# A change to a kernel

A Trainium2 kernel in raw Bass. Each change is traced through the code before it is run; then its result is given, and at the end why.

## The inputs

From the reference program:

~~~python
kernel_name = 'mk_dlrm_tower_d1_rec_r8_8a80e6'
~~~

The reference program's inputs, by name, type and shape:

~~~text
r_bottom_output: float32 [2048, 128]
ids: int32 [2048, 26]
tbl_0: float32 [12500, 128]
tbl_1: float32 [125000, 128]
tbl_2: float32 [1250, 128]
tbl_3: float32 [12500, 128]
tbl_4: float32 [1250, 128]
tbl_5: float32 [12500, 128]
tbl_6: float32 [12500, 128]
tbl_7: float32 [1250, 128]
tbl_8: float32 [1250, 128]
tbl_9: float32 [1000, 128]
tbl_10: float32 [12500, 128]
tbl_11: float32 [12500, 128]
tbl_12: float32 [1250, 128]
tbl_13: float32 [1250, 128]
tbl_14: float32 [12500, 128]
tbl_15: float32 [1250, 128]
tbl_16: float32 [12500, 128]
tbl_17: float32 [1250, 128]
tbl_18: float32 [1250, 128]
tbl_19: float32 [1250, 128]
tbl_20: float32 [1250, 128]
tbl_21: float32 [1000, 128]
tbl_22: float32 [1000, 128]
tbl_23: float32 [1250, 128]
tbl_24: float32 [1000, 128]
tbl_25: float32 [1250, 128]
W_top1: float32 [479, 512]
b_top1: float32 [512]
W_top2: float32 [512, 256]
b_top2: float32 [256]
W_top3: float32 [256, 1]
~~~

## The kernel

This version passes the check below.

~~~python
import concourse.bass as bass
from concourse import mybir
from contextlib import ExitStack
import numpy as np
P = 128
BATCH = 2048
TABLES = 26
NF = TABLES + 1
TABLE_ROWS = [12500, 125000, 1250, 12500, 1250, 12500, 12500, 1250, 1250, 1000, 12500, 12500, 1250, 1250,
              12500, 1250, 12500, 1250, 1250, 1250, 1250, 1000, 1000, 1250, 1000, 1250]
HOT = [9, 21, 22, 24, 2]
COLD = [t for t in range(TABLES) if t not in HOT]
HP = 125
CUT = [TABLE_ROWS[t] // HP for t in HOT]
PARTS = 2
NHOT, NCOLD = len(HOT), len(COLD)
NR = NCOLD + 1
ORDER = [0] + [t + 1 for t in COLD] + [t + 1 for t in HOT]
ROWS = 4
SBLK = ROWS * P
HALF = SBLK // 2
NSB = BATCH // SBLK
Q = 4
GPR = P // Q
GU = 4
UNITS = GPR // GU
NJ = NF - 1
H1, H2 = 512, 256
CHUNKS = [(1, 16), (16, 22), (22, 27)]
PAIRS = [sum(range(a, b)) for a, b in CHUNKS]
NPAIR = sum(PAIRS)
JGROUPS = [list(range(j, min(j + 4, NF))) for j in range(1, NF, 4)]
FGROUPS = [list(range(f, min(f + 4, NR))) for f in range(0, NR, 4)]
def pair_rows():
    row = {}
    for i in range(NF):
        for j in range(i + 1, NF):
            row[(i, j)] = len(row)
    return [row[tuple(sorted((ORDER[i], ORDER[j])))] for j in range(1, NF) for i in range(j)]
def dlrm_tower(nc, bottom, ids, hot_ids, tables, w1, b1, w2, b2, w3, out):
    F32 = mybir.dt.float32
    F32R = mybir.dt.float32r
    I32 = mybir.dt.int32
    U32 = mybir.dt.uint32
    ALU = mybir.AluOpType
    ACT = mybir.ActivationFunctionType
    with ExitStack() as ctx:
        def sb(name, shape, dt=F32):
            return ctx.enter_context(nc.sbuf_tensor(name, shape, dt))
        def psum(name, shape):
            return ctx.enter_context(nc.psum_tensor(name, shape, F32))
        def sem(name):
            return ctx.enter_context(nc.semaphore(name))
        idx_all = sb("idx_all", [P, NSB, ROWS, NCOLD], U32)
        idx_cur = sb("idx_cur", [P, ROWS, NCOLD], U32)
        rows = sb("rows", [P, ROWS, NR, P])
        hot_hi = [sb(f"hot_hi_{n}", [HP, CUT[n], P], F32R) for n in range(NHOT)]
        hot_lo = [sb(f"hot_lo_{n}", [HP, CUT[n], P], F32R) for n in range(NHOT)]
        hot_idf = sb("hot_idf", [P, NSB, HALF], F32R)
        onehot = sb("onehot", [HP, 2, PARTS, max(CUT) // PARTS, HALF], F32R)
        rowid = {c: sb(f"rowid_{c}", [HP, c]) for c in sorted(set(CUT))}
        embT = sb("embT", [P, 2, P, 32])
        botT = sb("botT", [P, SBLK])
        gram = sb("gram", [P, ROWS * GPR, NJ])
        wide = sb("wide", [P, H1 // P * SBLK])
        zT = sb("zT", [P, len(CHUNKS), SBLK])
        zrow = wide[:, 0:NPAIR * Q].rearrange("p (n q) -> p n q", q=Q)
        h1T = wide[:].rearrange("p (o b) -> p o b", o=H1 // P)
        h2T = zT[:, 0:H2 // P, :]
        yrow = sb("yrow", [1, SBLK])
        w1_sb = sb("w1_sb", [P, len(CHUNKS) + 1, H1])
        w2_sb = sb("w2_sb", [P, H1 // P, H2])
        w3_sb = sb("w3_sb", [P, H2 // P])
        b1_sb = sb("b1_sb", [P, H1 // P])
        b2_sb = sb("b2_sb", [P, H2 // P])
        ident = sb("ident", [P, P])
        identR = sb("identR", [P, P], F32R)
        perm = sb("perm", [P, 32, Q])
        gram_flat = gram[:].rearrange("p g j -> p (g j)")
        narrow, broad = 8 * P, 10 * P
        staging = [gram_flat[0:HP, 0:narrow], gram_flat[0:HP, narrow:2 * narrow], gram_flat[0:HP, 2 * narrow:3 * narrow],
                   wide[0:HP, 0:narrow],
                   gram_flat[0:HP, 0:broad], gram_flat[0:HP, broad:2 * broad], wide[0:HP, 0:broad]][:NHOT]
        stage_after = [0, 0, 0, 0, 2, 3, 4]
        hot_int = zT[:].rearrange("p c b -> p (c b)").bitcast(I32)[0:2 * NHOT, 0:NSB * HALF]
        featP = psum("featP", [P, 2, 4, P])
        gramP = psum("gramP", [P, 2, 512])
        idsP = psum("idsP", [P, 2, 2, HALF])
        postP = psum("postP", [P, 2, 512])
        ids_in = sem("ids_in")
        hot_ids_in = sem("hot_ids_in")
        table_in = [sem(f"table_in_{n}") for n in range(NHOT)]
        weights_in = sem("weights_in")
        hi_ready = sem("hi_ready")
        lo_ready = sem("lo_ready")
        ident_zero = sem("ident_zero")
        ident_ready = sem("ident_ready")
        rowid_ready = sem("rowid_ready")
        idf_zero = sem("idf_zero")
        consts_ready = sem("consts_ready")
        idx_ready = sem("idx_ready")
        gathers_begun = sem("gathers_begun")
        rows_in = [[sem(f"rows_in_{r}_{g}") for g in range(len(FGROUPS))] for r in range(ROWS)]
        bottom_in = [sem(f"bottom_in_{r}") for r in range(ROWS)]
        rows_used = [sem(f"rows_used_{r}") for r in range(ROWS)]
        onehot_ready = sem("onehot_ready")
        onehot_used = sem("onehot_used")
        ids_full = [sem(f"ids_full_{b}") for b in range(2)]
        feat_full = [sem(f"feat_full_{b}") for b in range(2)]
        feat_free = [sem(f"feat_free_{b}") for b in range(2)]
        gram_full = [sem(f"gram_full_{b}") for b in range(2)]
        gram_free = [sem(f"gram_free_{b}") for b in range(2)]
        post_full = [sem(f"post_full_{b}") for b in range(2)]
        post_free = [sem(f"post_free_{b}") for b in range(2)]
        y_stored = sem("y_stored")
        y_free = sem("y_free")
        bottom_t = bottom.rearrange("(t p) d -> t p d", p=P)
        NWEIGHTS = 8
        def order(h, more):
            first, second = 2 * h, 2 * h + 1
            mine, next_ones = [[("rows", r, g) for g in range(len(FGROUPS))] for r in (first, second)]
            uses = [("hot", h, 0)]
            for n in range(1, NHOT):
                uses += [("hot", h, n)] + mine[:1]
                mine = mine[1:]
            uses += mine
            if more:
                uses.append(next_ones.pop(0))
            for u in range(UNITS):
                uses.append(("gram", first, u))
                if more and u >= 2 and next_ones:
                    uses.append(next_ones.pop(0))
            uses += next_ones
            return uses + [("gram", second, u) for u in range(UNITS)]
        FEAT = [x for h in range(2) for x in order(h, True) if x[0] != "gram"]
        HOT_OF = [[("hot", h, n) for n in range(NHOT)] for h in range(2)]
        GRAM = [("gram", r, u) for r in range(ROWS) for u in range(UNITS)]
        IDS = [(h, v) for h in range(2) for v in range((NHOT + 1) // 2)]
        POST = ([("pairs", c) for c in range(len(JGROUPS))] + [("pairsT", c) for c in range(3)]
                + [("hidden1", o) for o in range(H1 // P)] + [("hidden2", o) for o in range(H2 // P)] + [("y", 0)])
        def used(ring, s, item):
            u = ring.index(item)
            return u % 2, s * len(ring[u % 2::2]) + u // 2
        SB_BATCHES = 2 * NHOT * PARTS
        def batch_at(h, n, k):
            return (h * NHOT + n) * PARTS + k
        def onehot_place(h, n):
            return (h * NHOT + n) % 2
        block = ctx.enter_context(nc.Block())
        @block.sync
        def _(sp):
            sp.dma_start(idx_all[:], ids.rearrange("(s r p) f -> p s r f", p=P, r=ROWS)).then_inc(ids_in, 16)
            sp.dma_start(hot_int, hot_ids).then_inc(hot_ids_in, 16)
            for r in range(ROWS):
                sp.dma_start(rows[:, r, 0, :], bottom_t[r]).then_inc(bottom_in[r], 16)
            for n, t in enumerate(HOT):
                if stage_after[n]:
                    sp.wait_ge(lo_ready, stage_after[n])
                sp.dma_start(staging[n], tables[t].rearrange("(p c) d -> p (c d)", p=HP)).then_inc(table_in[n], 16)
            n = 0
            for c, k in enumerate(PAIRS):
                sp.dma_start(w1_sb[0:k, c, :], w1[n:n + k, :]).then_inc(weights_in, 16)
                n += k
            sp.dma_start(w1_sb[:, 3, :], w1[NPAIR:NPAIR + P, :]).then_inc(weights_in, 16)
            sp.dma_start(w2_sb[:], w2.rearrange("(c p) n -> p c n", p=P)).then_inc(weights_in, 16)
            for dst, src in ((w3_sb, w3), (b1_sb, b1), (b2_sb, b2)):
                sp.dma_start(dst[:], src).then_inc(weights_in, 16)
            def store(s):
                b, n = used(POST, s, ("y", 0))
                sp.wait_ge(post_free[b], n + 2)
                where = out[:, bass.ds(s * SBLK, SBLK)]
                sp.dma_start(where, yrow[0:1, :]).then_inc(y_stored, 16)
                sp.wait_ge(y_stored, (s + 1) * 16)
                sp.sem_inc(y_free, 1)
            sp.sem_inc(y_free, 1)
            with sp.Fori(0, NSB - 1) as s:
                for r in range(ROWS):
                    sp.wait_ge(rows_used[r], s + 2)
                    sp.dma_start(rows[:, r, 0, :],
                                 bottom_t[bass.ds((s + 1) * ROWS + r, 1), :, :].rearrange("t p d -> (t p) d")
                                 ).then_inc(bottom_in[r], 16)
                store(s)
            store(NSB - 1)
            sp.wait_ge(y_stored, 16 * NSB)
        @block.gpsimd
        def _(pool):
            nc.gpsimd.memset(ident[:], 0.0).then_inc(ident_zero, 1)
            pool.wait_ge(ident_zero, 1)
            nc.gpsimd.affine_select(out=ident[:], in_=ident[:], compare_op=ALU.not_equal, fill=1.0, base=0,
                                    pattern=[[-1, P]], channel_multiplier=1).then_inc(ident_ready, 1)
            for c in rowid:
                nc.gpsimd.iota(rowid[c][:], [[1, c]], base=0, channel_multiplier=c,
                               allow_small_or_imprecise_dtypes=True).then_inc(rowid_ready, 1)
            pool.wait_ge(ids_in, 16)
            with pool.Fori(0, NSB) as s:
                for r in range(ROWS):
                    pool.wait_ge(rows_used[r], s + 1)
                    nc.gpsimd.tensor_copy(idx_cur[:, r, :],
                                          idx_all[:, bass.ds(s, 1), r, :].rearrange("p s f -> p (s f)")
                                          ).then_inc(idx_ready, 1)
                    pool.wait_ge(idx_ready, s * ROWS + (r + 1))
                    pool.sem_inc(gathers_begun, 1)
                    for k, t in enumerate(COLD):
                        nc.gpsimd.indirect_dma_start(
                            rows[:, r, k + 1, :], None, tables[t],
                            bass.IndirectOffsetOnAxis(ap=idx_cur[:, r, k:k + 1], axis=0),
                        ).then_inc(rows_in[r][(k + 1) // 4], 16)
        def copy(eng, dst, src):
            return nc.vector.tensor_copy(dst, src) if eng is nc.vector else nc.scalar.copy(dst, src)
        def copy_hot(wait, eng, s, h, n):
            b, k = used(FEAT, s, ("hot", h, n))
            wait(feat_full[b], k + 1)
            for tile in range(2):
                last = copy(eng, embT[:, tile, :, NR + n], featP[:, b, tile, :])
            last.then_inc(feat_free[b], 1)
        def copy_rows(wait, eng, s, r, g):
            b, k = used(FEAT, s, ("rows", r, g))
            wait(feat_full[b], k + 1)
            feats = FGROUPS[g]
            if g == 0:
                copy(eng, botT[:, r * P:(r + 1) * P], featP[:, b, 0, :])
            copy(eng, embT[:, r % 2, :, feats[0]:feats[-1] + 1],
                 featP[:, b, 0:len(feats), :].rearrange("p f b -> p b f")).then_inc(feat_free[b], 1)
        def copy_gram(wait, eng, s, r, u):
            b, k = used(GRAM, s, ("gram", r, u))
            wait(gram_full[b], k + 1)
            lo = r * GPR + GU * u
            for q in range(Q):
                last = copy(eng, gram[32 * q:32 * q + 32, lo:lo + GU, :],
                            gramP[32 * q:32 * q + 32, b, 0:GU * Q * NJ].rearrange(
                                "p (g c) -> p g c", g=GU)[:, :, q * NJ:(q + 1) * NJ])
            last.then_inc(gram_free[b], 1)
        def copy_post(wait, eng, s, kind, c):
            b, k = used(POST, s, (kind, c))
            wait(post_full[b], k + 1)
            if kind == "pairs":
                for m, j in enumerate(JGROUPS[c]):
                    at = j * (j - 1) // 2
                    op = copy(eng, zrow[:, at:at + j, :].rearrange("p n q -> p (n q)"),
                              postP[:, b, m * P:m * P + Q * j])
            elif kind == "pairsT":
                n = PAIRS[c]
                op = copy(eng, zT[0:n, c, :].rearrange("p (g q) -> p g q", q=Q),
                          postP[0:n, b, :].rearrange("p (q g) -> p g q", q=Q))
            elif kind == "y":
                wait(y_free, s + 1)
                op = copy(eng, yrow[0:1, :], postP[0:1, b, :])
            else:
                dst = (h1T if kind == "hidden1" else h2T)[:, c, :]
                wait(weights_in, 16 * NWEIGHTS)
                bias = (b1_sb if kind == "hidden1" else b2_sb)[:, c:c + 1]
                if eng is nc.vector:
                    op = nc.vector.tensor_scalar(dst, postP[:, b, :], bias, 0.0, ALU.add, ALU.max)
                else:
                    op = nc.scalar.activation(dst, postP[:, b, :], ACT.Relu, bias=bias)
            op.then_inc(post_free[b], 1)
        def on_vector(item):
            return POST.index(item) % 2 == 0
        @block.vector
        def _(dve):
            wait = dve.wait_ge
            nc.vector.memset(embT[:, :, :, NF:32], 0.0).then_inc(consts_ready, 1)
            nc.vector.memset(hot_idf[:].bitcast(F32), 0.0).then_inc(idf_zero, 1)
            wait(ident_ready, 1)
            nc.vector.tensor_copy(perm[:], ident[:].rearrange("p (q i) -> p i q", q=Q)).then_inc(consts_ready, 1)
            nc.vector.tensor_copy(identR[:], ident[:]).then_inc(consts_ready, 1)
            wait(hot_ids_in, 16)
            wait(idf_zero, 1)
            nc.vector.tensor_copy(hot_idf[0:2 * NHOT, :, :].rearrange("p s b -> p (s b)"),
                                  hot_int).then_inc(consts_ready, 1)
            wait(rowid_ready, len(rowid))
            def split(n):
                wait(hi_ready, n + 1)
                nc.vector.tensor_tensor(hot_lo[n][:].rearrange("p c d -> p (c d)"), staging[n],
                                        hot_hi[n][:].bitcast(F32).rearrange("p c d -> p (c d)"),
                                        ALU.subtract).then_inc(lo_ready, 1)
            def make_onehot(s, h, n):
                b, k = used(IDS, s, (h, n // 2))
                if n % 2 == 0:
                    wait(ids_full[b], k + 1)
                m = CUT[n] // PARTS
                for k in range(PARTS):
                    wait(onehot_used, s * SB_BATCHES + (SB_BATCHES + batch_at(h, n, k) - 2 * PARTS + 1))
                    nc.vector.tensor_tensor(
                        onehot[:, onehot_place(h, n), k, 0:m, :],
                        idsP[0:HP, b, n % 2, :].unsqueeze(1).to_broadcast([HP, m, HALF]),
                        rowid[CUT[n]][:, k * m:(k + 1) * m].unsqueeze(2).to_broadcast([HP, m, HALF]),
                        ALU.is_equal).then_inc(onehot_ready, 1)
            def superblock(s, more):
                for h in range(2):
                    for n in range(2, NHOT):
                        make_onehot(s, h, n)
                    if h == 0 or more:
                        for n in range(2):
                            make_onehot(*((s, 1) if h == 0 else (s + 1, 0)), n)
                for item in POST:
                    if on_vector(item):
                        copy_post(wait, nc.vector, s, *item)
            for free in (feat_free, gram_free, post_free):
                for b in range(2):
                    dve.sem_inc(free[b], 1)
            dve.sem_inc(onehot_used, SB_BATCHES)
            for n in range(NHOT):
                split(n)
                if n < 2:
                    make_onehot(0, 0, n)
            with dve.Fori(0, NSB - 1) as s:
                superblock(s, True)
            superblock(NSB - 1, False)
        @block.scalar
        def _(act):
            wait = act.wait_ge
            for n in range(NHOT):
                wait(table_in[n], 16)
                nc.scalar.copy(hot_hi[n][:].rearrange("p c d -> p (c d)"), staging[n]).then_inc(hi_ready, 1)
            def superblock(s, more):
                for h in range(2):
                    for kind, x, y in order(h, h == 0 or more):
                        copy_of = {"hot": copy_hot, "rows": copy_rows, "gram": copy_gram}[kind]
                        copy_of(wait, nc.scalar, s, x, y)
                for item in POST:
                    if not on_vector(item):
                        copy_post(wait, nc.scalar, s, *item)
            with act.Fori(0, NSB - 1) as s:
                superblock(s, True)
            superblock(NSB - 1, False)
        @block.tensor
        def _(pe):
            wait = pe.wait_ge
            for r in range(ROWS):
                pe.sem_inc(rows_used[r], 1)
            wait(ident_ready, 1)
            wait(consts_ready, 4)
            def spread_ids(s, h, v):
                b, k = used(IDS, s, (h, v))
                for n in range(2 * v, min(2 * v + 2, NHOT)):
                    row = 2 * n + h
                    last = nc.tensor.matmul(idsP[:, b, n % 2, :], identR[:, row:row + 1].to_broadcast([P, P]),
                                            hot_idf[:, bass.ds(s, 1), :].rearrange("p s b -> p (s b)"),
                                            start=True, stop=True)
                last.then_inc(ids_full[b], 1)
            def used_last_batch(item):
                uses = [x for h in range(2) for x in order(h, True)]
                at = uses.index(item)
                return at > 0 and uses[at - 1][0] == "hot"
            def pick_hot(s, h, n):
                b, k = used(FEAT, s, ("hot", h, n))
                wait(feat_free[b], k + 1)
                acc = featP[:, b, 0:2, :].rearrange("p t b -> p (t b)")
                m = CUT[n] // PARTS
                for k in range(PARTS):
                    wait(onehot_ready, s * SB_BATCHES + (batch_at(h, n, k) + 1))
                    for c in range(m):
                        columns = onehot[:, onehot_place(h, n), k, c, :]
                        first, end = k == c == 0, k == PARTS - 1 and c == m - 1
                        hi = nc.tensor.matmul(acc, hot_hi[n][:, k * m + c, :], columns, start=first, stop=False)
                        lo = nc.tensor.matmul(acc, hot_lo[n][:, k * m + c, :], columns, start=False, stop=end)
                        if first and used_last_batch(("hot", h, n)):
                            hi.then_inc(onehot_used, 1)
                    if k < PARTS - 1:
                        lo.then_inc(onehot_used, 1)
                lo.then_inc(feat_full[b], 1)
            def transpose_rows(s, r, g):
                b, k = used(FEAT, s, ("rows", r, g))
                feats = FGROUPS[g]
                if g == 0:
                    wait(bottom_in[r], (s + 1) * 16)
                wait(rows_in[r][g], (s + 1) * (16 * sum(1 for f in feats if f > 0)))
                wait(feat_free[b], k + 1)
                for m, f in enumerate(feats):
                    last = nc.tensor.transpose(featP[:, b, m, :], rows[:, r, f, :], ident[:])
                    if m == 0 and used_last_batch(("rows", r, g)):
                        last.then_inc(onehot_used, 1)
                last.then_inc(feat_full[b], 1)
            def gram_unit(s, r, u):
                b, k = used(GRAM, s, ("gram", r, u))
                if u == 0:
                    for side in range(2):
                        its = [x for x in FEAT[side::2] if x in HOT_OF[r // 2] or x[:2] == ("rows", r)]
                        fb, fk = used(FEAT, s, its[-1])
                        wait(feat_free[fb], fk + 2)
                wait(gram_free[b], k + 1)
                for m in range(GU):
                    at = (GU * u + m) * Q
                    last = nc.tensor.matmul(gramP[:, b, m * Q * NJ:(m + 1) * Q * NJ],
                                            embT[:, r % 2, at:at + Q, :].rearrange("p b f -> p (b f)"),
                                            embT[:, r % 2, at:at + Q, 1:NF], start=True, stop=True)
                    if u == m == 0:
                        last.then_inc(rows_used[r], 1)
                last.then_inc(gram_full[b], 1)
            def begin(s, *item):
                b, k = used(POST, s, item)
                wait(post_free[b], k + 1)
                return b
            def copied(s, *item):
                b, k = used(POST, s, item)
                wait(post_free[b], k + 2)
            def tower(s):
                for item in GRAM[-2:]:
                    b, k = used(GRAM, s, item)
                    wait(gram_free[b], k + 2)
                for c, js in enumerate(JGROUPS):
                    b = begin(s, "pairs", c)
                    for m, j in enumerate(js):
                        last = nc.tensor.transpose(postP[:, b, m * P:(m + 1) * P], gram[:, :, j - 1],
                                                   perm[:].rearrange("p i q -> p (i q)"))
                    last.then_inc(post_full[b], 1)
                for item in (("pairs", len(JGROUPS) - 2), ("pairs", len(JGROUPS) - 1)):
                    copied(s, *item)
                wait(weights_in, 16 * NWEIGHTS)
                for c, n in enumerate(PAIRS):
                    b = begin(s, "pairsT", c)
                    o = sum(PAIRS[:c])
                    for q in range(Q):
                        last = nc.tensor.transpose(postP[0:n, b, q * P:(q + 1) * P], zrow[:, o:o + n, q], ident[:])
                    last.then_inc(post_full[b], 1)
                for o in range(H1 // P):
                    b = begin(s, "hidden1", o)
                    col = slice(o * P, (o + 1) * P)
                    nc.tensor.matmul(postP[:, b, :], w1_sb[:, 3, col], botT[:], start=True, stop=False)
                    for c, n in enumerate(PAIRS):
                        if o == 0:
                            copied(s, "pairsT", c)
                        last = nc.tensor.matmul(postP[:, b, :], w1_sb[0:n, c, col], zT[0:n, c, :],
                                                start=False, stop=c == 2)
                    last.then_inc(post_full[b], 1)
                for o in range(H2 // P):
                    b = begin(s, "hidden2", o)
                    for k in range(H1 // P):
                        if o == 0:
                            copied(s, "hidden1", k)
                        last = nc.tensor.matmul(postP[:, b, :], w2_sb[:, k, o * P:(o + 1) * P], h1T[:, k, :],
                                                start=k == 0, stop=k == H1 // P - 1)
                    last.then_inc(post_full[b], 1)
                b = begin(s, "y", 0)
                for k in range(H2 // P):
                    copied(s, "hidden2", k)
                    last = nc.tensor.matmul(postP[0:1, b, :], w3_sb[:, k:k + 1], h2T[:, k, :],
                                            start=k == 0, stop=k == H2 // P - 1)
                last.then_inc(post_full[b], 1)
            def superblock(s, more):
                for h in range(2):
                    for kind, x, y in order(h, h == 0 or more):
                        if kind == "rows":
                            transpose_rows(s, x, y)
                        elif kind == "gram":
                            gram_unit(s, x, y)
                        else:
                            if y % 2 == 0:
                                if y + 2 < NHOT:
                                    spread_ids(s, h, y // 2 + 1)
                                elif h == 0:
                                    spread_ids(s, 1, 0)
                                elif more:
                                    spread_ids(s + 1, 0, 0)
                            if more and h == 0:
                                wait(lo_ready, y + 1)
                            pick_hot(s, h, y)
                tower(s)
            spread_ids(0, 0, 0)
            with pe.Fori(0, NSB - 1) as s:
                superblock(s, True)
            superblock(NSB - 1, False)
def kernel(**inputs):
    import concourse.bacc as _bacc
    from concourse import mybir as _mybir
    from concourse.bass_utils import run_bass_kernel_spmd as _run
    nc = _bacc.Bacc("TRN2", target_bir_lowering=False, num_devices=1)
    arrays = {}
    def dram(name, a):
        a = np.ascontiguousarray(a)
        arrays[name] = a
        return nc.dram_tensor(name, a.shape, _mybir.dt.from_np(a.dtype), kind="ExternalInput").ap()
    def columns(name):
        return np.asarray(inputs[name]).reshape(-1, P).T
    w1 = np.asarray(inputs["W_top1"])
    order = pair_rows() + list(range(NPAIR, w1.shape[0]))
    all_ids = np.asarray(inputs["ids"])
    hot_ids = all_ids[:, HOT].reshape(NSB, 2, HALF, NHOT).transpose(3, 1, 0, 2).reshape(2 * NHOT, NSB * HALF)
    bottom = dram("bottom", inputs["r_bottom_output"])
    ids = dram("ids", np.ascontiguousarray(all_ids[:, COLD]).view(np.uint32))
    hot = dram("hot_ids", hot_ids)
    tables = [dram(f"table_{t}", inputs[f"tbl_{t}"]) for t in range(TABLES)]
    w = [dram("w1", w1[order]), dram("b1", columns("b_top1")), dram("w2", inputs["W_top2"]),
         dram("b2", columns("b_top2")), dram("w3", columns("W_top3"))]
    out = nc.dram_tensor("y", (1, BATCH), _mybir.dt.float32, kind="ExternalOutput").ap()
    dlrm_tower(nc, bottom, ids, hot, tables, *w, out)
    r = _run(nc, [arrays], core_ids=[0])
    return r.results[0]["y"].reshape(BATCH, 1)
~~~

## The check

Each version is built for the chip and then run in the instruction-level simulator with its race detector on. The run must end, and the outputs must be finite and agree with the reference within bounds. A version can fail by a data race, a semaphore race, a deadlock, NaN or inf, wrong values, a read of memory that it has not written, or a refusal by the build. The simulator fills memory that was never written with NaN and refuses most reads of bytes that still belong to an earlier tile. The race detector takes semaphore waits and drains, with what follows from them, as order. Queue order serves between TensorE's matmuls and transposes, except in the row-tile case below; on another engine it does not order a compute instruction's write after an earlier compute instruction's read, whatever the distance. It also counts as data races, when nothing orders them, two engines on one PSUM bank and 32-partition quadrant, reads included; two matmuls from different row tiles of one tiling mode into one bank and quadrant; and two Pool instructions in which different Q7 cores both read or both write the same 16 partitions, the cores being counted from each operand's start partition. A wait on an engine's compute instruction covers its earlier compute instructions. Most reads of SBUF or PSUM bytes last written under another tensor's name are refused, padding included.

## Change 1, to the kernel above

~~~diff
--- before.py
+++ after.py
@@ -26,17 +26,22 @@
 UNITS = GPR // GU
 NJ = NF - 1
 H1, H2 = 512, 256
-CHUNKS = [(1, 16), (16, 22), (22, 27)]
-PAIRS = [sum(range(a, b)) for a, b in CHUNKS]
-NPAIR = sum(PAIRS)
-JGROUPS = [list(range(j, min(j + 4, NF))) for j in range(1, NF, 4)]
+SLOTS = [(m, i) for m in range(NJ // 2) for i in range(2 * m + 2)]
+NSLOT = len(SLOTS)
+REST = NSLOT - P
+REST_AT = 64
+MGROUPS = [list(range(m, min(m + 4, NJ // 2))) for m in range(0, NJ // 2, 4)]
+W1_PARTS = 4
 FGROUPS = [list(range(f, min(f + 4, NR))) for f in range(0, NR, 4)]
-def pair_rows():
+def w1_rows():
     row = {}
     for i in range(NF):
         for j in range(i + 1, NF):
             row[(i, j)] = len(row)
-    return [row[tuple(sorted((ORDER[i], ORDER[j])))] for j in range(1, NF) for i in range(j)]
+    of = [[row.get(tuple(sorted((ORDER[i], ORDER[2 * m + 1 + k]))), -1) for m, i in SLOTS] for k in range(2)]
+    gap = [-1] * (REST_AT - REST)
+    rest = of[0][P:] + gap + of[1][P:] + gap
+    return [of[0][:P], of[1][:P], rest, [len(row) + d for d in range(P)]]
 def dlrm_tower(nc, bottom, ids, hot_ids, tables, w1, b1, w2, b2, w3, out):
     F32 = mybir.dt.float32
     F32R = mybir.dt.float32r
@@ -60,15 +65,14 @@
         onehot = sb("onehot", [HP, 2, PARTS, max(CUT) // PARTS, HALF], F32R)
         rowid = {c: sb(f"rowid_{c}", [HP, c]) for c in sorted(set(CUT))}
         embT = sb("embT", [P, 2, P, 32])
-        botT = sb("botT", [P, SBLK])
-        gram = sb("gram", [P, ROWS * GPR, NJ])
-        wide = sb("wide", [P, H1 // P * SBLK])
-        zT = sb("zT", [P, len(CHUNKS), SBLK])
-        zrow = wide[:, 0:NPAIR * Q].rearrange("p (n q) -> p n q", q=Q)
-        h1T = wide[:].rearrange("p (o b) -> p o b", o=H1 // P)
-        h2T = zT[:, 0:H2 // P, :]
-        yrow = sb("yrow", [1, SBLK])
-        w1_sb = sb("w1_sb", [P, len(CHUNKS) + 1, H1])
+        botT = sb("botT", [P, HALF])
+        gram = sb("gram", [P, NJ, 2 * GPR])
+        zrow = sb("zrow", [P, 2 * P, Q])
+        zT = sb("zT", [P, 3, HALF])
+        h1T = sb("h1T", [P, H1 // P, HALF])
+        h2T = sb("h2T", [P, H2 // P, HALF])
+        yrow = sb("yrow", [1, HALF])
+        w1_sb = sb("w1_sb", [P, W1_PARTS, H1])
         w2_sb = sb("w2_sb", [P, H1 // P, H2])
         w3_sb = sb("w3_sb", [P, H2 // P])
         b1_sb = sb("b1_sb", [P, H1 // P])
@@ -76,13 +80,12 @@
         ident = sb("ident", [P, P])
         identR = sb("identR", [P, P], F32R)
         perm = sb("perm", [P, 32, Q])
-        gram_flat = gram[:].rearrange("p g j -> p (g j)")
-        narrow, broad = 8 * P, 10 * P
-        staging = [gram_flat[0:HP, 0:narrow], gram_flat[0:HP, narrow:2 * narrow], gram_flat[0:HP, 2 * narrow:3 * narrow],
-                   wide[0:HP, 0:narrow],
-                   gram_flat[0:HP, 0:broad], gram_flat[0:HP, broad:2 * broad], wide[0:HP, 0:broad]][:NHOT]
-        stage_after = [0, 0, 0, 0, 2, 3, 4]
-        hot_int = zT[:].rearrange("p c b -> p (c b)").bitcast(I32)[0:2 * NHOT, 0:NSB * HALF]
+        gram_flat = gram[:].rearrange("p j g -> p (j g)")
+        staging = [gram_flat[0:HP, 0:CUT[0] * P], h1T[:].rearrange("p o b -> p (o b)")[0:HP, 0:CUT[1] * P],
+                   gram_flat[0:HP, 0:CUT[2] * P], h1T[:].rearrange("p o b -> p (o b)")[0:HP, 0:CUT[3] * P],
+                   gram_flat[0:HP, 0:CUT[4] * P]]
+        stage_after = [0, 0, 1, 2, 3]
+        hot_int = rows[0:2 * NHOT, ROWS - 1, 1:1 + NSB * HALF // P, :].rearrange("p f d -> p (f d)").bitcast(I32)
         featP = psum("featP", [P, 2, 4, P])
         gramP = psum("gramP", [P, 2, 512])
         idsP = psum("idsP", [P, 2, 2, HALF])
@@ -115,7 +118,7 @@
         y_stored = sem("y_stored")
         y_free = sem("y_free")
         bottom_t = bottom.rearrange("(t p) d -> t p d", p=P)
-        NWEIGHTS = 8
+        NWEIGHTS = 5
         def order(h, more):
             first, second = 2 * h, 2 * h + 1
             mine, next_ones = [[("rows", r, g) for g in range(len(FGROUPS))] for r in (first, second)]
@@ -136,8 +139,9 @@
         HOT_OF = [[("hot", h, n) for n in range(NHOT)] for h in range(2)]
         GRAM = [("gram", r, u) for r in range(ROWS) for u in range(UNITS)]
         IDS = [(h, v) for h in range(2) for v in range((NHOT + 1) // 2)]
-        POST = ([("pairs", c) for c in range(len(JGROUPS))] + [("pairsT", c) for c in range(3)]
-                + [("hidden1", o) for o in range(H1 // P)] + [("hidden2", o) for o in range(H2 // P)] + [("y", 0)])
+        POST = [(h, *step) for h in range(2) for step in
+                [("pairs", c) for c in range(len(MGROUPS))] + [("pairsT", 0), ("pairsT", 1)]
+                + [("hidden1", 0), ("hidden1", 1), ("hidden2", 0), ("y", 0)]]
         def used(ring, s, item):
             u = ring.index(item)
             return u % 2, s * len(ring[u % 2::2]) + u // 2
@@ -157,31 +161,28 @@
                 if stage_after[n]:
                     sp.wait_ge(lo_ready, stage_after[n])
                 sp.dma_start(staging[n], tables[t].rearrange("(p c) d -> p (c d)", p=HP)).then_inc(table_in[n], 16)
-            n = 0
-            for c, k in enumerate(PAIRS):
-                sp.dma_start(w1_sb[0:k, c, :], w1[n:n + k, :]).then_inc(weights_in, 16)
-                n += k
-            sp.dma_start(w1_sb[:, 3, :], w1[NPAIR:NPAIR + P, :]).then_inc(weights_in, 16)
+            sp.dma_start(w1_sb[:], w1.rearrange("(c p) n -> p c n", p=P)).then_inc(weights_in, 16)
             sp.dma_start(w2_sb[:], w2.rearrange("(c p) n -> p c n", p=P)).then_inc(weights_in, 16)
             for dst, src in ((w3_sb, w3), (b1_sb, b1), (b2_sb, b2)):
                 sp.dma_start(dst[:], src).then_inc(weights_in, 16)
-            def store(s):
-                b, n = used(POST, s, ("y", 0))
+            def store(s, h):
+                b, n = used(POST, s, (h, "y", 0))
                 sp.wait_ge(post_free[b], n + 2)
-                where = out[:, bass.ds(s * SBLK, SBLK)]
-                sp.dma_start(where, yrow[0:1, :]).then_inc(y_stored, 16)
-                sp.wait_ge(y_stored, (s + 1) * 16)
+                sp.dma_start(out[:, bass.ds(s * SBLK + h * HALF, HALF)], yrow[0:1, :]).then_inc(y_stored, 16)
+                sp.wait_ge(y_stored, s * 32 + (16 * h + 16))
                 sp.sem_inc(y_free, 1)
             sp.sem_inc(y_free, 1)
             with sp.Fori(0, NSB - 1) as s:
-                for r in range(ROWS):
-                    sp.wait_ge(rows_used[r], s + 2)
-                    sp.dma_start(rows[:, r, 0, :],
-                                 bottom_t[bass.ds((s + 1) * ROWS + r, 1), :, :].rearrange("t p d -> (t p) d")
-                                 ).then_inc(bottom_in[r], 16)
-                store(s)
-            store(NSB - 1)
-            sp.wait_ge(y_stored, 16 * NSB)
+                for h in range(2):
+                    for r in (2 * h, 2 * h + 1):
+                        sp.wait_ge(rows_used[r], s + 2)
+                        sp.dma_start(rows[:, r, 0, :],
+                                     bottom_t[bass.ds((s + 1) * ROWS + r, 1), :, :].rearrange("t p d -> (t p) d")
+                                     ).then_inc(bottom_in[r], 16)
+                    store(s, h)
+            for h in range(2):
+                store(NSB - 1, h)
+            sp.wait_ge(y_stored, 2 * 16 * NSB)
         @block.gpsimd
         def _(pool):
             nc.gpsimd.memset(ident[:], 0.0).then_inc(ident_zero, 1)
@@ -218,41 +219,48 @@
             wait(feat_full[b], k + 1)
             feats = FGROUPS[g]
             if g == 0:
-                copy(eng, botT[:, r * P:(r + 1) * P], featP[:, b, 0, :])
+                copy(eng, botT[:, r % 2 * P:(r % 2 + 1) * P], featP[:, b, 0, :])
             copy(eng, embT[:, r % 2, :, feats[0]:feats[-1] + 1],
                  featP[:, b, 0:len(feats), :].rearrange("p f b -> p b f")).then_inc(feat_free[b], 1)
         def copy_gram(wait, eng, s, r, u):
             b, k = used(GRAM, s, ("gram", r, u))
             wait(gram_full[b], k + 1)
-            lo = r * GPR + GU * u
+            lo = r % 2 * GPR + GU * u
             for q in range(Q):
-                last = copy(eng, gram[32 * q:32 * q + 32, lo:lo + GU, :],
+                last = copy(eng, gram[32 * q:32 * q + 32, :, lo:lo + GU],
                             gramP[32 * q:32 * q + 32, b, 0:GU * Q * NJ].rearrange(
-                                "p (g c) -> p g c", g=GU)[:, :, q * NJ:(q + 1) * NJ])
+                                "p (g c) -> p c g", g=GU)[:, q * NJ:(q + 1) * NJ, :])
             last.then_inc(gram_free[b], 1)
-        def copy_post(wait, eng, s, kind, c):
-            b, k = used(POST, s, (kind, c))
+        def copy_post(wait, eng, s, h, kind, c):
+            b, k = used(POST, s, (h, kind, c))
             wait(post_full[b], k + 1)
             if kind == "pairs":
-                for m, j in enumerate(JGROUPS[c]):
-                    at = j * (j - 1) // 2
-                    op = copy(eng, zrow[:, at:at + j, :].rearrange("p n q -> p (n q)"),
-                              postP[:, b, m * P:m * P + Q * j])
+                for x, m in enumerate(MGROUPS[c]):
+                    at, n = SLOTS.index((m, 0)), 2 * m + 2
+                    op = copy(eng, zrow[:, at:at + n, :].rearrange("p n q -> p (n q)"),
+                              postP[:, b, x * P:x * P + Q * n])
             elif kind == "pairsT":
-                n = PAIRS[c]
-                op = copy(eng, zT[0:n, c, :].rearrange("p (g q) -> p g q", q=Q),
-                          postP[0:n, b, :].rearrange("p (q g) -> p g q", q=Q))
+                src = postP[:, b, :].rearrange("p (q k g) -> p k g q", q=Q, k=2)
+                if c == 0:
+                    op = copy(eng, zT[:, 0:2, :].rearrange("p k (g q) -> p k g q", q=Q), src)
+                else:
+                    dst = zT[:, 2, :].rearrange("p (g q) -> p g q", q=Q)
+                    for k in range(2):
+                        op = copy(eng, dst[REST_AT * k:REST_AT * (k + 1), :, :], src[0:REST_AT, k, :, :])
             elif kind == "y":
-                wait(y_free, s + 1)
-                op = copy(eng, yrow[0:1, :], postP[0:1, b, :])
+                wait(y_free, s * 2 + (h + 1))
+                op = copy(eng, yrow[0:1, :], postP[0:1, b, 0:HALF])
             else:
-                dst = (h1T if kind == "hidden1" else h2T)[:, c, :]
                 wait(weights_in, 16 * NWEIGHTS)
-                bias = (b1_sb if kind == "hidden1" else b2_sb)[:, c:c + 1]
-                if eng is nc.vector:
-                    op = nc.vector.tensor_scalar(dst, postP[:, b, :], bias, 0.0, ALU.add, ALU.max)
-                else:
-                    op = nc.scalar.activation(dst, postP[:, b, :], ACT.Relu, bias=bias)
+                for k in range(2):
+                    o = 2 * c + k
+                    dst = (h1T if kind == "hidden1" else h2T)[:, o, :]
+                    bias = (b1_sb if kind == "hidden1" else b2_sb)[:, o:o + 1]
+                    src = postP[:, b, k * HALF:(k + 1) * HALF]
+                    if eng is nc.vector:
+                        op = nc.vector.tensor_scalar(dst, src, bias, 0.0, ALU.add, ALU.max)
+                    else:
+                        op = nc.scalar.activation(dst, src, ACT.Relu, bias=bias)
             op.then_inc(post_free[b], 1)
         def on_vector(item):
             return POST.index(item) % 2 == 0
@@ -260,6 +268,7 @@
         def _(dve):
             wait = dve.wait_ge
             nc.vector.memset(embT[:, :, :, NF:32], 0.0).then_inc(consts_ready, 1)
+            nc.vector.memset(zrow[:, NSLOT:, :], 0.0).then_inc(consts_ready, 1)
             nc.vector.memset(hot_idf[:].bitcast(F32), 0.0).then_inc(idf_zero, 1)
             wait(ident_ready, 1)
             nc.vector.tensor_copy(perm[:], ident[:].rearrange("p (q i) -> p i q", q=Q)).then_inc(consts_ready, 1)
@@ -293,9 +302,9 @@
                     if h == 0 or more:
                         for n in range(2):
                             make_onehot(*((s, 1) if h == 0 else (s + 1, 0)), n)
-                for item in POST:
-                    if on_vector(item):
-                        copy_post(wait, nc.vector, s, *item)
+                    for item in POST:
+                        if item[0] == h and on_vector(item):
+                            copy_post(wait, nc.vector, s, *item)
             for free in (feat_free, gram_free, post_free):
                 for b in range(2):
                     dve.sem_inc(free[b], 1)
@@ -318,9 +327,9 @@
                     for kind, x, y in order(h, h == 0 or more):
                         copy_of = {"hot": copy_hot, "rows": copy_rows, "gram": copy_gram}[kind]
                         copy_of(wait, nc.scalar, s, x, y)
-                for item in POST:
-                    if not on_vector(item):
-                        copy_post(wait, nc.scalar, s, *item)
+                    for item in POST:
+                        if item[0] == h and not on_vector(item):
+                            copy_post(wait, nc.scalar, s, *item)
             with act.Fori(0, NSB - 1) as s:
                 superblock(s, True)
             superblock(NSB - 1, False)
@@ -330,7 +339,7 @@
             for r in range(ROWS):
                 pe.sem_inc(rows_used[r], 1)
             wait(ident_ready, 1)
-            wait(consts_ready, 4)
+            wait(consts_ready, 5)
             def spread_ids(s, h, v):
                 b, k = used(IDS, s, (h, v))
                 for n in range(2 * v, min(2 * v + 2, NHOT)):
@@ -388,54 +397,57 @@
                     if u == m == 0:
                         last.then_inc(rows_used[r], 1)
                 last.then_inc(gram_full[b], 1)
-            def begin(s, *item):
-                b, k = used(POST, s, item)
-                wait(post_free[b], k + 1)
-                return b
-            def copied(s, *item):
-                b, k = used(POST, s, item)
-                wait(post_free[b], k + 2)
-            def tower(s):
-                for item in GRAM[-2:]:
-                    b, k = used(GRAM, s, item)
+            def tower(s, h):
+                def begin(*item):
+                    b, k = used(POST, s, (h, *item))
+                    wait(post_free[b], k + 1)
+                    return b
+                def copied(*item):
+                    b, k = used(POST, s, (h, *item))
+                    wait(post_free[b], k + 2)
+                for u in (UNITS - 2, UNITS - 1):
+                    b, k = used(GRAM, s, ("gram", 2 * h + 1, u))
                     wait(gram_free[b], k + 2)
-                for c, js in enumerate(JGROUPS):
-                    b = begin(s, "pairs", c)
-                    for m, j in enumerate(js):
-                        last = nc.tensor.transpose(postP[:, b, m * P:(m + 1) * P], gram[:, :, j - 1],
+                for c, ms in enumerate(MGROUPS):
+                    b = begin("pairs", c)
+                    for x, m in enumerate(ms):
+                        last = nc.tensor.transpose(postP[:, b, x * P:(x + 1) * P],
+                                                   gram[:, 2 * m:2 * m + 2, :].rearrange("p j g -> p (j g)"),
                                                    perm[:].rearrange("p i q -> p (i q)"))
                     last.then_inc(post_full[b], 1)
-                for item in (("pairs", len(JGROUPS) - 2), ("pairs", len(JGROUPS) - 1)):
-                    copied(s, *item)
                 wait(weights_in, 16 * NWEIGHTS)
-                for c, n in enumerate(PAIRS):
-                    b = begin(s, "pairsT", c)
-                    o = sum(PAIRS[:c])
+                for c in (len(MGROUPS) - 2, len(MGROUPS) - 1):
+                    copied("pairs", c)
+                for c in range(2):
+                    b = begin("pairsT", c)
                     for q in range(Q):
-                        last = nc.tensor.transpose(postP[0:n, b, q * P:(q + 1) * P], zrow[:, o:o + n, q], ident[:])
+                        last = nc.tensor.transpose(postP[:, b, q * P:(q + 1) * P], zrow[:, c * P:(c + 1) * P, q], ident[:])
                     last.then_inc(post_full[b], 1)
-                for o in range(H1 // P):
-                    b = begin(s, "hidden1", o)
-                    col = slice(o * P, (o + 1) * P)
-                    nc.tensor.matmul(postP[:, b, :], w1_sb[:, 3, col], botT[:], start=True, stop=False)
-                    for c, n in enumerate(PAIRS):
-                        if o == 0:
-                            copied(s, "pairsT", c)
-                        last = nc.tensor.matmul(postP[:, b, :], w1_sb[0:n, c, col], zT[0:n, c, :],
-                                                start=False, stop=c == 2)
+                for c in range(2):
+                    b = begin("hidden1", c)
+                    for k in range(2):
+                        o = 2 * c + k
+                        bank = postP[:, b, k * HALF:(k + 1) * HALF]
+                        col = slice(o * P, (o + 1) * P)
+                        nc.tensor.matmul(bank, w1_sb[:, 3, col], botT[:], start=True, stop=False)
+                        for part in range(3):
+                            if o == 0 and part != 1:
+                                copied("pairsT", part // 2)
+                            last = nc.tensor.matmul(bank, w1_sb[:, part, col], zT[:, part, :],
+                                                    start=False, stop=part == 2)
                     last.then_inc(post_full[b], 1)
+                b = begin("hidden2", 0)
                 for o in range(H2 // P):
-                    b = begin(s, "hidden2", o)
                     for k in range(H1 // P):
-                        if o == 0:
-                            copied(s, "hidden1", k)
-                        last = nc.tensor.matmul(postP[:, b, :], w2_sb[:, k, o * P:(o + 1) * P], h1T[:, k, :],
-                                                start=k == 0, stop=k == H1 // P - 1)
-                    last.then_inc(post_full[b], 1)
-                b = begin(s, "y", 0)
+                        if o == 0 and k % 2 == 0:
+                            copied("hidden1", k // 2)
+                        last = nc.tensor.matmul(postP[:, b, o * HALF:(o + 1) * HALF], w2_sb[:, k, o * P:(o + 1) * P],
+                                                h1T[:, k, :], start=k == 0, stop=k == H1 // P - 1)
+                last.then_inc(post_full[b], 1)
+                b = begin("y", 0)
+                copied("hidden2", 0)
                 for k in range(H2 // P):
-                    copied(s, "hidden2", k)
-                    last = nc.tensor.matmul(postP[0:1, b, :], w3_sb[:, k:k + 1], h2T[:, k, :],
+                    last = nc.tensor.matmul(postP[0:1, b, 0:HALF], w3_sb[:, k:k + 1], h2T[:, k, :],
                                             start=k == 0, stop=k == H2 // P - 1)
                 last.then_inc(post_full[b], 1)
             def superblock(s, more):
@@ -456,7 +468,7 @@
                             if more and h == 0:
                                 wait(lo_ready, y + 1)
                             pick_hot(s, h, y)
-                tower(s)
+                    tower(s, h)
             spread_ids(0, 0, 0)
             with pe.Fori(0, NSB - 1) as s:
                 superblock(s, True)
@@ -474,14 +486,15 @@
     def columns(name):
         return np.asarray(inputs[name]).reshape(-1, P).T
     w1 = np.asarray(inputs["W_top1"])
-    order = pair_rows() + list(range(NPAIR, w1.shape[0]))
+    zero = np.zeros((1, H1), w1.dtype)
+    w1 = np.concatenate([w1[r:r + 1] if r >= 0 else zero for part in w1_rows() for r in part])
     all_ids = np.asarray(inputs["ids"])
     hot_ids = all_ids[:, HOT].reshape(NSB, 2, HALF, NHOT).transpose(3, 1, 0, 2).reshape(2 * NHOT, NSB * HALF)
     bottom = dram("bottom", inputs["r_bottom_output"])
     ids = dram("ids", np.ascontiguousarray(all_ids[:, COLD]).view(np.uint32))
     hot = dram("hot_ids", hot_ids)
     tables = [dram(f"table_{t}", inputs[f"tbl_{t}"]) for t in range(TABLES)]
-    w = [dram("w1", w1[order]), dram("b1", columns("b_top1")), dram("w2", inputs["W_top2"]),
+    w = [dram("w1", w1), dram("b1", columns("b_top1")), dram("w2", inputs["W_top2"]),
          dram("b2", columns("b_top2")), dram("w3", columns("W_top3"))]
     out = nc.dram_tensor("y", (1, BATCH), _mybir.dt.float32, kind="ExternalOutput").ap()
     dlrm_tower(nc, bottom, ids, hot, tables, *w, out)
~~~

### Trace

1. The hunks, in order.
- Constants: CHUNKS, PAIRS and JGROUPS become SLOTS, REST, MGROUPS and `w1_rows`.
- Buffers: botT, gram, zT and yrow shrink to one half; zrow, h1T and h2T get their own tensors; w1_sb has 4 parts.
- Staging: gram_flat and h1T with a new `stage_after`; `hot_int` moves from zT into `rows`.
- NWEIGHTS becomes 5, and POST carries h.
- SP: one w1 load, and a store per half.
- `copy_rows`, `copy_gram` and `copy_post`: re-indexed.
- DVE: a zrow memset increments consts_ready, and PE now waits for 5.
- DVE, ACT and PE: the tower runs per half.
- Host: w1 is padded with zero rows.

2. Constants. NJ = 26, so m runs 0..12 and NSLOT = 2+4+...+26 = 182; REST = 54. `w1_rows` gives 128 + 128 + (54+10+54+10) + 128 = 512 rows, which matches "(c p) n" with c = 4. For k = 0, j = 2m+1, the last i equals j; that pair is not in `row`, so it yields -1 and a zero row. MGROUPS has 4 groups.

3. Buffers. gram goes from 13312 to 6656 bytes and wide's 8192 becomes zrow 4096 plus h1T 4096; zT falls from 6144 to 3072, h2T adds 2048, botT and yrow lose 1024 each. The total falls, so space is no concern.

4. Staging. CUT is [8, 8, 8, 8, 10]. gram_flat has 26*64 = 1664 columns, at least 1280; h1T has 1024, exactly 8*128. Load 2 overwrites load 0's bytes after lo_ready >= 1, load 3 overwrites load 1's after 2, and load 4 overwrites load 2's after 3. Each split waits `hi_ready, n + 1`, so ACT's read is covered too. These reuses are ordered. The first gram copies come only after PE's `wait(lo_ready, y + 1)` has reached 5.

5. `hot_int` is `rows[0:2 * NHOT, ROWS - 1, 1:1 + NSB * HALF // P, :]`. NSB = 4 and HALF = 256, so this is rows[0:10, 3, 1:9, :]: 10 partitions, 1024 words each. The shape matches hot_ids (10, 1024). The writer is `sp.dma_start(hot_int, hot_ids).then_inc(hot_ids_in, 16)`; the reader is DVE's copy into hot_idf after `wait(hot_ids_in, 16)`. Feature 0 of block 3, the bottom load, lies outside.
Who else writes rows[:, 3, 1:9, :]? The gathers: `nc.gpsimd.indirect_dma_start(rows[:, r, k + 1, :], ...)` with r = 3, k = 0..7, over all 128 partitions. Do they wait for the DVE read?

6. Pool's waits before the r = 3 gathers at s = 0 are: ident_zero >= 1, ids_in >= 16, `rows_used[r], s + 1` = 1 for r = 0..3, and idx_ready up to 4. idx_ready is Pool's own increment, and ids_in concerns idx_all only. rows_used[3] gets its first increment from PE's opening lines: `for r in range(ROWS): pe.sem_inc(rows_used[r], 1)`. Those stand before `wait(ident_ready, 1)` and `wait(consts_ready, 5)`, so the value 1 says nothing about hot_idf. No line of Pool waits for hot_ids_in or consts_ready.

7. Could order come indirectly? SP issues the ids load before the hot_ids load, so ids_in >= 16 says nothing about hot_ids; the Trainium skill's DMA page says that two DMAs are not ordered by a shared engine or queue and that only a completion semaphore gives order. The gathers for r = 0..2 are issued before those for r = 3, but Pool does not wait for them, nor would that involve DVE. DVE's hot_idf copy itself waits for ident_ready, idf_zero and hot_ids_in; none of these is gated by, or gates, the gathers.
So gather (3, k) writes partitions 0..9 unordered with the hot_ids DMA's write and with DVE's read of the same bytes. If the gather lands first, rows hold ids where embeddings belong; if it lands between, hot_idf holds float bits read as integers. Both pairs are races whatever the timing happens to be. In the earlier placement zT had no early writer, which is what made the missing wait harmless.

8. consts_ready: embT, zrow, perm, identR and hot_idf make five increments, so 5 is reachable and means all. zrow[:, 182:] is zero before any PE read.

9. POST has 10 items per half, 20 in all, 10 per bank. The h = 0 "y" is index 9: bank 1, k = 10s + 4; SP waits k + 2, which is the initial 1 plus k + 1 copies. y_free starts at 1 and is awaited at 2s + h + 1; y_stored is awaited at 32s + 16h + 16. These agree.

10. `copy_gram`: output [32, 26, 4] against "p c g" [32, 26, 4] agrees. Sample index is g*4 + q with g = (r % 2)*32 + GU*u + m, matching botT. Operands start on quadrant boundaries.

11. hidden1 places two finished groups in one bank, one after the other. The PSUM page has start clear the bits and not the data, so the first half's sums survive. hidden2 likewise.

12. Half-to-half reuse: rows of blocks 2 and 3 are transposed only after PE's `tower(s, 0)`, and ACT's botT and gram copies wait for feat_full and gram_full. DVE makes one-hots (s, 1, 0) and (s, 1, 1) before half 0's POST; they wait on picks 3 and 4 of half 0, which precede the tower. No cycle appears.

13. Weighing. Numerics, counters and layouts hold; the single fault is `hot_int` placed under the first gathers of block 3, with Pool's permission given by an unconditional increment. The missing order exists on every schedule, so the detector should report it at the start, before any wrong value can be compared. The forecast is a data race in rows[0:10, 3, 1:9, :].

Verdict before the run: it fails with a data race (chance of passing: 4 in 100).

### Result

The version failed with a data race.

~~~text
RaceCondition: Single-core race (core 0)
WRITE(rows) without proper synchronization with prior op READ(rows) which is DVE instruction #6, but this WRITE is only synchronized with DVE instructions through #0. The current op is SDMA packets on SWDGE queue 0 (qPoolDynamic) engines 0,1,2,3,4,5,6,7,8,9,10,11,12,13,14,15 (#63 on engine 0).
Prior Instruction I-483 : DVE TensorCopy wait:S[idf_zero]>=1 out=[dt.float32r@hot_idf_set:[[1024, 10], [1, 1024]]] in=[dt.int32@rows_set+8576:[[11264, 10], [1, 1024]]]  update:S[consts_ready]++1
Current Instruction I-410 :  PL DMACopy out=[dt.float32@rows_set+8576:[[11264, 128], [1, 128]]] in=[dt.float32@table_0_set:[[128, 12500], [1, 128]], dt.uint32@idx_cur_set+63:[[84, 128], [1, 1]], R[Pool_last_index_408]] queue=qPoolDynamic mode=Copy oob_is_err=True cce_op=AluOpType.bypass single_packet=False ant_dge_precooked=False  update:S[rows_in_3_0]+=16
~~~

## Trying a fix

Steps 5 to 7 found this fault. The message's WRITE I-410 is block 3's first gather, at rows_set+8576 with update rows_in_3_0; the prior READ, I-483, is DVE's hot_idf copy, instruction #6, while Pool's order reaches only #0. Pool needs `consts_ready` at 5 before that block.

~~~diff
--- before.py
+++ after.py
@@ -196,4 +196,6 @@
             with pool.Fori(0, NSB) as s:
                 for r in range(ROWS):
+                    if r == ROWS - 1:
+                        pool.wait_ge(consts_ready, 5)
                     pool.wait_ge(rows_used[r], s + 1)
                     nc.gpsimd.tensor_copy(idx_cur[:, r, :],
~~~

Five DVE increments exist and the hot_idf copy makes the last. DVE had already waited for hot_ids_in, so the gathers follow both the load and the read. Pool signals ident_ready before its loop, and none of the five needs a gather, so no cycle arises; later rounds find the count still at 5. Blocks 0 to 2 keep their early start. The remaining risk is a fault in the per-half tower that the early race hid; its counters and layouts recount well. Chance of passing: 88 in 100.

The patched version passed the check.

The pass confirms that the reported race is gone and that nothing else stops the simulated run; the patched version was not run on a chip. This is a cure: hot_idf's copy makes the last of the five increments. Block 3's first index copy and gathers now come after DVE's five constant writes, and later trips repeat a wait already met. Moving PE's opening `rows_used[3]` increment behind `wait(consts_ready, 5)` is another place, untested.

## Why change 1 failed

The check takes semaphore waits as order, and PE's opening credit on `rows_used[3]`, given before any wait, carries none of DVE's progress. Before the change, zT's later writers stood behind PE's `wait(consts_ready, 4)`. The Trainium skill's DMA page agrees that between DMAs a completion semaphore gives order. Before block 3's first gathers Pool waited on no semaphore that follows the DVE read, so a chip is exposed too: a gather that lands before the read could corrupt the ids, and a `hot_ids` load that lands after a gather could overwrite embeddings. Which comes first on a chip was not measured.

The trace in hindsight. The forecast before the run was right. Steps 6 and 7 decided it, and both hold. The message settles the DVE read against the gather. Step 7's other pair, the hot_ids DMA's write against the gather's write, is not named and remains likely; the patched version orders it too, since DVE waits for hot_ids_in before the copy that Pool now awaits. The failure did not test the doubts closed in steps 8 to 12; the patched version differs only in Pool's added wait, so its pass supports them in the simulator.

To carry over. When scratch data is moved into a buffer that another queue fills, list that buffer's first-trip writers and check that their waits depend on the scratch's last read; a credit granted without waiting for that read gives no such order.
